# A change to a kernel

A Trainium2 kernel in Tile. Each change is traced through the code before it is run; then its result is given, and at the end why.

## The inputs

From the reference program:

~~~python
kernel_name = 'mk_adaln_d1_jaxref_r4_e0b12a'
_drawn_inputs = setup_inputs
def setup_inputs(seed: int=0):
    np.random.seed(seed)
    _w = jnp.asarray
    def _L0_attn_setup():
        import jax, jax.numpy as jnp
        import numpy as np
        key = jax.random.key(seed)
        k1, k2, k3 = jax.random.split(key, 3)
        N, S, D = (8, 512, 256)
        x = jax.random.normal(k1, (N, S, D), dtype=jnp.float32)
        std = np.sqrt(2.0 / D).astype(np.float32)
        w_lhs = jax.random.normal(k2, (1, 1, D), dtype=jnp.float32) * std
        w_rhs = jax.random.normal(k3, (1, 1, D), dtype=jnp.float32) * std
        return {'x': x, 'w_lhs': w_lhs, 'w_rhs': w_rhs}
    _L0_attn_in = _L0_attn_setup()
    def _L0_ffn_setup():
        import jax, jax.numpy as jnp
        import numpy as np
        HIDDEN = 256
        INTER = 1024
        key = jax.random.key(seed)
        k1, k2, k3, k4, k5 = jax.random.split(key, 5)
        hidden_states = jax.random.normal(k1, (4, 512, HIDDEN), dtype=jnp.float32)
        W1 = jax.random.normal(k2, (HIDDEN, INTER), dtype=jnp.float32) * (1.0 / np.sqrt(HIDDEN))
        b1 = jax.random.normal(k3, (INTER,), dtype=jnp.float32) * 0.02
        W2 = jax.random.normal(k4, (INTER, HIDDEN), dtype=jnp.float32) * (1.0 / np.sqrt(INTER))
        b2 = jax.random.normal(k5, (HIDDEN,), dtype=jnp.float32) * 0.02
        return {'hidden_states': hidden_states, 'W1': W1, 'b1': b1, 'W2': W2, 'b2': b2}
    _L0_ffn_in = _L0_ffn_setup()
    _L0_c = _w((lambda *s: np.random.randn(*s).astype(np.float32) * 0.05)(8, 256))
    _L0_wmod = _w((lambda *s: np.random.randn(*s).astype(np.float32) * 0.05)(256, 6 * 256) * 256 ** (-0.5))
    _d = {'L0_attn_x': _L0_attn_in['x'], 'L0_attn_w_lhs': _L0_attn_in['w_lhs'], 'L0_attn_w_rhs': _L0_attn_in['w_rhs'], 'L0_ffn_W1': _L0_ffn_in['W1'], 'L0_ffn_b1': _L0_ffn_in['b1'], 'L0_ffn_W2': _L0_ffn_in['W2'], 'L0_ffn_b2': _L0_ffn_in['b2'], 'L0_c': _L0_c, 'L0_wmod': _L0_wmod}
    _x0 = _d['L0_attn_x']
    _d['L0_attn_x'] = jax.random.normal(jax.random.fold_in(jax.random.key(seed), 1), (8, 1024, 256), dtype=_x0.dtype)
    del _x0
    return _d
def setup_inputs(seed=0):
    import zlib
    import numpy as np
    out = dict(_drawn_inputs(seed))
    spreads = {}
    factors = {'L0_attn_w_lhs': 8.0, 'L0_attn_w_rhs': 8.0, 'L0_ffn_b1': 8.0, 'L0_ffn_b2': 8.0}
    for name, (base, spread) in spreads.items():
        noise = np.random.default_rng([zlib.crc32(name.encode()), seed]).standard_normal(out[name].shape)
        drawn = base * np.exp(spread * noise) if base else spread * noise
        out[name] = jnp.asarray(drawn.astype(out[name].dtype))
    for name, factor in factors.items():
        out[name] = (out[name] * factor).astype(out[name].dtype)
    return out
~~~

## The kernel

This version passes the check below.

~~~python
from contextlib import ExitStack
import concourse.bass as bass
import concourse.tile as tile
from concourse import bass_isa, mybir
from concourse.bass import ds, ts
from concourse.masks import make_identity
from concourse._compat import with_exitstack
F32 = mybir.dt.float32
F32R = mybir.dt.float32r
AF = mybir.ActivationFunctionType
ALU = mybir.AluOpType
PSUM = bass.MemoryType.PSUM
P = 128
EPS = 1e-5
GATE_MIN = 0.25
@with_exitstack
def adaln_block_kernel(
    ctx: ExitStack,
    tc: tile.TileContext,
    x: bass.AP,
    w_lhs: bass.AP,
    w_rhs: bass.AP,
    W1: bass.AP,
    b1: bass.AP,
    W2: bass.AP,
    b2: bass.AP,
    c: bass.AP,
    wmod: bass.AP,
    out: bass.AP,
):
    nc = tc.nc
    B, S, D = x.shape
    INTER = W1.shape[1]
    ND = D // P
    NI = INTER // P
    H = 512
    NH = S // H
    TH = H // P
    NT = S // P
    G = B * NH
    HW = D + 2
    const = ctx.enter_context(tc.tile_pool(name="const", bufs=1))
    sb = ctx.enter_context(tc.tile_pool(name="sb", bufs=2))
    ps = ctx.enter_context(tc.tile_pool(name="ps", bufs=2, space=PSUM))
    dram = ctx.enter_context(tc.tile_pool(name="dram", bufs=1, space=bass.MemoryType.DRAM))
    def bank(tag, name, bufs):
        return ps.tile([P, H], F32, tag=tag, name=name, bufs=bufs)
    def acc_bank(name):
        return bank("acc", name, 4)
    def tr_bank(name):
        return bank("tr", name, 2)
    def s_tile(name):
        return sb.tile([P, H], F32, tag="s", name=name, bufs=12)
    def row_tile(name):
        return sb.tile([P, D], F32, tag="row", name=name, bufs=4)
    c_sb = row_tile("c_sb")[:B]
    nc.sync.dma_start(out=c_sb, in_=c)
    NV = NI + 2 * ND
    vecs = const.tile([NV, P], F32, name="vecs")
    nc.scalar.dma_start(out=vecs[0:NI, :], in_=b1.rearrange("(k p) -> k p", p=P))
    nc.scalar.dma_start(
        out=vecs[NI : NI + ND, :], in_=w_lhs.rearrange("a b (k p) -> (a b k) p", p=P)
    )
    nc.scalar.dma_start(
        out=vecs[NI + ND : NV, :], in_=w_rhs.rearrange("a b (k p) -> (a b k) p", p=P)
    )
    wm = {}
    def load_wm(n, eng):
        for k in range(ND):
            wm[k, n] = s_tile(f"wm_{k}_{n}")
            eng.dma_start(out=wm[k, n], in_=wmod[ts(k, P), ts(n, H)])
    load_wm(0, nc.sync)
    xl_t = {}
    def load_x(b, g):
        t = sb.tile([P, TH, D], F32, tag="xl", name=f"xl_{b}_{g}", bufs=2)
        nc.sync.dma_start(
            out=t, in_=x[b, ds(g * H, H), :].rearrange("(t p) d -> p t d", p=P)
        )
        xl_t[b, g] = t
    load_x(0, 0)
    load_x(0, 1)
    load_wm(1, nc.scalar)
    load_wm(2, nc.scalar)
    b2_row = const.tile([P, D], F32, name="b2_row")
    nc.scalar.dma_start(out=b2_row, in_=b2.partition_broadcast(P))
    ident = const.tile([P, P], F32, name="ident")
    make_identity(nc, ident)
    neghalf = const.tile([P, TH], F32, name="neghalf")
    nc.gpsimd.memset(neghalf, -0.5)
    den = row_tile("den")[:B]
    nc.scalar.activation(den, c_sb, AF.Exp, scale=-1.0)
    nc.vector.tensor_scalar(den, den, 1.0, None, ALU.add)
    nc.vector.reciprocal(den, den)
    nc.vector.tensor_tensor(den, c_sb, den, ALU.mult)
    pt = tr_bank("pt_c")
    for k in range(ND):
        nc.tensor.transpose(pt[:, ts(k, B)], den[:, ts(k, P)], ident[:B, :B])
    nc.tensor.transpose(pt[:, ds(ND * B, NV)], vecs, ident[:NV, :NV])
    scT = const.tile([P, ND, B], F32, name="scT")
    nc.vector.tensor_copy(scT.rearrange("p k b -> p (k b)"), pt[:, : ND * B])
    cols = const.tile([P, NV], F32, name="cols")
    nc.vector.tensor_copy(cols, pt[:, ds(ND * B, NV)])
    b1_col = lambda i: cols[:, i : i + 1]
    wl_col = lambda k: cols[:, NI + k : NI + k + 1]
    wr_col = lambda k: cols[:, NI + ND + k : NI + ND + k + 1]
    rows_d = dram.tile([6, B, D], F32, name="rows_d")
    def modulation(n):
        pm = acc_bank(f"pm_{n}")
        for k in range(ND):
            nc.tensor.matmul(
                pm[:B, :], lhsT=scT[:, k, :], rhs=wm[k, n], start=(k == 0), stop=(k == ND - 1)
            )
        m = s_tile(f"mod_{n}").rearrange("p (s d) -> p s d", d=D)[:B]
        nc.vector.tensor_copy(m.rearrange("b s d -> b (s d)"), pm[:B, :])
        for j in range(2):
            s, v = 2 * n + j, m[:, j, :]
            if s in (1, 4):
                nc.vector.tensor_scalar(v, v, 1.0, None, ALU.add)
            if s in (2, 5):
                sign = row_tile(f"sign_{s}")[:B]
                neg = row_tile(f"neg_{s}")[:B]
                nc.vector.tensor_scalar(sign, v, 0.0, 2.0, ALU.is_ge, ALU.mult)
                nc.vector.tensor_scalar(sign, sign, -1.0, None, ALU.add)
                nc.vector.tensor_scalar(neg, v, -1.0, None, ALU.mult)
                nc.vector.tensor_tensor(v, v, neg, ALU.max)
                nc.vector.tensor_scalar(v, v, GATE_MIN, None, ALU.max)
                nc.vector.tensor_tensor(v, v, sign, ALU.mult)
            nc.sync.dma_start(out=rows_d[s], in_=v)
    rows_t = {}
    def load_rows(b, which):
        for s in which:
            t = sb.tile([P, D], F32, tag=f"r{s}", name=f"r{s}_{b}", bufs=1 if s < 2 else 2)
            nc.sync.dma_start(out=t, in_=rows_d[s, b : b + 1].partition_broadcast(P))
            rows_t[b, s] = t
    w1h = const.tile([P, ND, INTER], F32R, name="w1h")
    w1l = const.tile([P, ND, INTER], F32R, name="w1l")
    w2h = const.tile([P, NI, D], F32R, name="w2h")
    w2l = const.tile([P, NI, D], F32R, name="w2l")
    def split(hi, lo, src, eng):
        if eng is nc.scalar:
            nc.scalar.copy(hi, src)
        else:
            nc.vector.tensor_copy(hi, src)
        nc.vector.tensor_tensor(lo, src, hi.bitcast(F32), ALU.subtract)
    def load_w1(k, j):
        t = s_tile(f"w1s_{k}_{j}")
        nc.sync.dma_start(out=t, in_=W1[ts(k, P), ts(j, H)])
        split(w1h[:, k, ts(j, H)], w1l[:, k, ts(j, H)], t, nc.scalar)
    def load_w2(j):
        t = s_tile(f"w2s_{j}")
        nc.sync.dma_start(
            out=t.rearrange("p (i d) -> p i d", d=D),
            in_=W2[ds(j * 2 * P, 2 * P), :].rearrange("(i p) d -> p i d", p=P),
        )
        sl = lambda w: w[:, ts(j, 2), :].rearrange("p i d -> p (i d)")
        split(sl(w2h), sl(w2l), t, nc.scalar)
    def norm_stats(mv, src, name):
        st = sb.tile([P, nc.vector.BN_STATS_DIM], F32, tag="st", name=f"st_{name}", bufs=4)
        nc.vector.bn_stats(st, src)
        nc.vector.bn_aggr(mv, st)
    def rstd_of(r, var, n):
        nc.vector.tensor_scalar(r, var, EPS, None, ALU.add)
        nc.gpsimd.tensor_tensor(r, r, neghalf[:, :n], ALU.pow)
    hh = [const.tile([P, HW], F32R, name=f"hh_{t}") for t in range(NT)]
    hl = [const.tile([P, D], F32R, name=f"hl_{t}") for t in range(NT)]
    for t in range(NT):
        nc.gpsimd.memset(hh[t][:, D:HW].bitcast(F32), 1.0)
    h_t, T_t = {}, {}
    def ln1(b, g):
        xl = xl_t[b, g]
        mv = sb.tile([P, TH, 2], F32, tag="mva", name=f"mva_{b}_{g}")
        r = sb.tile([P, TH], F32, tag="ra", name=f"ra_{b}_{g}")
        for t in range(TH):
            norm_stats(mv[:, t, :], xl[:, t, :], f"a{b}_{g}_{t}")
        rstd_of(r, mv[:, :, 1], TH)
        h = sb.tile([P, TH, D], F32, tag="h", name=f"h_{b}_{g}", bufs=2)
        h_t[b, g] = h
        for t in range(TH):
            nc.vector.tensor_scalar(
                h[:, t, :], xl[:, t, :], mv[:, t, 0:1], r[:, t : t + 1],
                ALU.subtract, ALU.mult,
            )
        for t in range(0, TH, 2):
            hp = h[:, t : t + 2, :]
            for s, op in ((1, ALU.mult), (0, ALU.add)):
                row = rows_t[b, s].unsqueeze(1).broadcast_to([P, 2, D])
                nc.gpsimd.tensor_tensor(hp, hp, row, op)
    def transpose_h(b, g, k):
        h = h_t[b, g]
        if k == 0:
            for n in ("lh", "ll", "rh", "rl"):
                T_t[n, b, g] = sb.tile(
                    [P, ND, H], F32R, tag=f"{n}{g}", name=f"{n}_{b}_{g}", bufs=1
                )
        pt = tr_bank(f"pth_{b}_{g}_{k}")
        for t in range(TH):
            nc.tensor.transpose(pt[:, ts(t, P)], h[:, t, ts(k, P)], ident)
        for n, w in (("l", wl_col(k)), ("r", wr_col(k))):
            hi, lo = T_t[n + "h", b, g][:, k, :], T_t[n + "l", b, g][:, k, :]
            nc.scalar.activation(hi, pt, AF.Copy, scale=w)
            nc.vector.scalar_tensor_tensor(
                lo, pt, w, hi.bitcast(F32), ALU.mult, ALU.subtract
            )
    def split_h(b, t):
        src = h_t[b, t // TH][:, t % TH, :]
        split(hh[t][:, :D], hl[t], src, nc.scalar)
    S_t, M_t = {}, {}
    def put(b, g, j, c0, src):
        n = src.shape[1]
        if (b, g, j) not in S_t:
            S_t[b, g, j] = s_tile(f"s_{b}_{g}_{j}")
        nc.scalar.copy(S_t[b, g, j][:, ds(c0, n)], src)
        if (b, g) not in M_t:
            M_t[b, g] = sb.tile([P, H], F32, tag="m", name=f"m_{b}_{g}", bufs=2)
            assert n == H
            nc.vector.tensor_copy(M_t[b, g], src)
        else:
            m = M_t[b, g][:, ds(c0, n)]
            nc.vector.tensor_tensor(m, src, m, ALU.max)
    def score_rows(b, gt, i, gs, c0):
        pa = acc_bank(f"ps_{b}_{gt}_{i}_{gs}")
        o = pa[:, c0:H]
        n = 0
        for k in range(ND):
            for wn, mn in (("rh", "lh"), ("rh", "ll"), ("rl", "lh")):
                nc.tensor.matmul(
                    o,
                    lhsT=T_t[wn, b, gt][:, k, ts(i, P)],
                    rhs=T_t[mn, b, gs][:, k, c0:H],
                    start=(n == 0),
                    stop=(n == 3 * ND - 1),
                )
                n += 1
        return o
    def diagonal(b, g):
        base = g * TH
        for i in range(TH):
            c0 = min(i, TH - 2) * P
            put(b, g, base + i, c0, score_rows(b, g, i, g, c0))
        for i in range(1, TH):
            n = min(i, TH - 2)
            pt = tr_bank(f"pts_{b}_{g}_{i}")
            for q in range(n):
                nc.tensor.transpose(
                    pt[:, ts(q, P)], S_t[b, g, base + q][:, ts(i, P)], ident
                )
            put(b, g, base + i, 0, pt[:, : n * P])
    def scores(b, g):
        if g == 0:
            diagonal(b, 0)
            for i in range(TH):
                put(b, 0, TH + i, 0, score_rows(b, 1, i, 0, 0))
            for i in range(TH):
                pt = tr_bank(f"ptq_{b}_{i}")
                for q in range(TH):
                    nc.tensor.transpose(
                        pt[:, ts(q, P)], S_t[b, 0, TH + q][:, ts(i, P)], ident
                    )
                put(b, 1, i, 0, pt)
        else:
            diagonal(b, 1)
        mb = sb.tile([P, H], F32, tag="mb", name=f"mb_{b}_{g}", bufs=1)
        nc.gpsimd.partition_all_reduce(mb, M_t[b, g], P, bass_isa.ReduceOp.max)
        M_t[b, g, "all"] = mb
    P_t = {}
    def softmax_tile(b, g, j):
        s = S_t[b, g, j]
        nc.gpsimd.tensor_tensor(s, s, M_t[b, g, "all"], ALU.subtract)
        e = acc_bank(f"e_{b}_{g}_{j}")
        nc.scalar.activation(e, s, AF.Exp)
        ph = sb.tile([P, H], F32R, tag="ph", name=f"ph_{b}_{g}_{j}", bufs=NT)
        pl = sb.tile([P, H], F32R, tag="pl", name=f"pl_{b}_{g}_{j}", bufs=NT)
        split(ph, pl, e, nc.scalar)
        P_t[b, g, j] = (ph, pl)
    x2_t, xr_t, h2_t = {}, {}, {}
    def load_xr(b, g, i):
        t = sb.tile([P, D], F32, tag="xr", name=f"xr_{b}_{g}_{i}", bufs=3)
        nc.sync.dma_start(out=t, in_=x[b, ds((g * TH + i) * P, P), :])
        xr_t[b, g, i] = t
    def attend(b, g, i):
        po = acc_bank(f"po_{b}_{g}_{i}")
        for j in range(NT):
            ph, pl = P_t[b, g, j]
            for n, (w, m, wd) in enumerate(((ph, hh, HW), (ph, hl, D), (pl, hh, HW))):
                nc.tensor.matmul(
                    po[:, :wd],
                    lhsT=w[:, ts(i, P)],
                    rhs=m[j][:, :wd],
                    start=(j == 0 and n == 0),
                    stop=(j == NT - 1 and n == 2),
                )
        rl = sb.tile([P, 1], F32, tag="rl", name=f"rl_{b}_{g}_{i}", bufs=4)
        nc.vector.reciprocal(rl, po[:, D : D + 1])
        x2 = sb.tile([P, D], F32, tag="x2", name=f"x2_{b}_{g}_{i}", bufs=7)
        nc.vector.scalar_tensor_tensor(
            x2, po[:, :D], rl, rows_t[b, 2], ALU.mult, ALU.mult
        )
        nc.vector.tensor_tensor(x2, x2, xr_t[b, g, i], ALU.add)
        x2_t[b, g, i] = x2
    def ln2(b, g, i):
        if i == 0:
            h2_t[b, g] = tuple(
                sb.tile([P, ND, H], F32R, tag=f"h2{n}", name=f"h2{n}_{b}_{g}", bufs=1)
                for n in "hl"
            )
        x2 = x2_t[b, g, i]
        mv = sb.tile([P, 2], F32, tag="mvb", name=f"mvb_{b}_{g}_{i}", bufs=4)
        r = sb.tile([P, 1], F32, tag="rb", name=f"rb_{b}_{g}_{i}", bufs=4)
        norm_stats(mv, x2, f"b{b}_{g}_{i}")
        rstd_of(r, mv[:, 1:2], 1)
        xn = row_tile(f"xn_{b}_{g}_{i}")
        nc.vector.scalar_tensor_tensor(
            xn, x2, mv[:, 0:1], rows_t[b, 4], ALU.subtract, ALU.mult
        )
        nc.vector.scalar_tensor_tensor(xn, xn, r, rows_t[b, 3], ALU.mult, ALU.add)
        pt = tr_bank(f"ptx_{b}_{g}_{i}")[:, :D]
        for k in range(ND):
            nc.tensor.transpose(pt[:, ts(k, P)], xn[:, ts(k, P)], ident)
        hi, lo = (h2[:, :, ts(i, P)] for h2 in h2_t[b, g])
        split(hi, lo, pt.rearrange("p (k s) -> p k s", k=ND), nc.scalar)
    def ffn(b, g, hooks):
        hi, lo = h2_t[b, g]
        yb = [bank("y", f"py_{b}_{g}_{i}", 2) for i in range(TH // 2)]
        py = [yb[t // 2][:, ts(t % 2, D)] for t in range(TH)]
        f_t = {}
        def up(i):
            pf = acc_bank(f"pf_{b}_{g}_{i}")
            n = 0
            for k in range(ND):
                for w, m in ((w1h, hi), (w1h, lo), (w1l, hi)):
                    nc.tensor.matmul(
                        pf, lhsT=w[:, k, ts(i, P)], rhs=m[:, k, :],
                        start=(n == 0), stop=(n == 3 * ND - 1),
                    )
                    n += 1
            fh = sb.tile([P, H], F32R, tag="fh", name=f"fh_{b}_{g}_{i}", bufs=3)
            fl = sb.tile([P, H], F32R, tag="fl", name=f"fl_{b}_{g}_{i}", bufs=3)
            nc.scalar.activation(pf, pf, AF.Relu, bias=b1_col(i))
            split(fh, fl, pf, nc.scalar)
            f_t[i] = (fh, fl)
        def down(i):
            fh, fl = f_t[i]
            for t in range(TH):
                for n, (w, m) in enumerate(((fh, w2h), (fh, w2l), (fl, w2h))):
                    nc.tensor.matmul(
                        py[t], lhsT=w[:, ts(t, P)], rhs=m[:, i, :],
                        start=(i == 0 and n == 0 and t % 2 == 0),
                        stop=(i == NI - 1 and n == 2),
                        skip_group_check=True,
                    )
        LAG = 2
        for i in range(NI + LAG):
            if i < NI:
                up(i)
                for hook in hooks.get(i, ()):
                    hook()
            if i >= LAG:
                down(i - LAG)
        last = (b, g) == (B - 1, NH - 1)
        for t in range(TH):
            y = row_tile(f"y_{b}_{g}_{t}")
            x2 = x2_t[b, g, t]
            eng = nc.vector if last else nc.gpsimd
            nc.vector.tensor_tensor(y, py[t], b2_row, ALU.add)
            eng.tensor_tensor(y, y, rows_t[b, 5], ALU.mult)
            eng.tensor_tensor(x2, x2, y, ALU.add)
            nc.sync.dma_start(out=out[b, ds((g * TH + t) * P, P), :], in_=x2)
    modulation(0)
    load_rows(0, (0, 1))
    modulation(1)
    modulation(2)
    load_rows(0, (2, 3, 4, 5))
    for g in range(NH):
        ln1(0, g)
        for k in range(ND):
            transpose_h(0, g, k)
    for t in range(NT):
        split_h(0, t)
    for k in range(ND):
        for j in range(INTER // H):
            load_w1(k, j)
    for j in range(NI // 2):
        load_w2(j)
    scores(0, 0)
    for i in range(TH):
        load_xr(0, 0, i)
    for j in range(NT):
        softmax_tile(0, 0, j)
    for i in range(TH):
        attend(0, 0, i)
        ln2(0, 0, i)
    for q in range(G):
        b, g = divmod(q, NH)
        nxt = divmod(q + 1, NH) if q + 1 < G else None
        hooks = {i: [] for i in range(NI)}
        def at(i, f, *a):
            hooks[i].append(lambda: f(*a))
        if nxt:
            scores(*nxt)
            for i in range(TH):
                load_xr(*nxt, i)
            for j in range(NT):
                at(j, softmax_tile, *nxt, j)
        if g == 0 and b + 1 < B:
            load_x(b + 1, 0)
            load_x(b + 1, 1)
            load_rows(b + 1, (0, 1))
            at(1, ln1, b + 1, 0)
            at(4, transpose_h, b + 1, 0, 0)
            at(5, transpose_h, b + 1, 0, 1)
            at(4, ln1, b + 1, 1)
        if g == NH - 1 and b + 1 < B:
            load_rows(b + 1, (2, 3, 4, 5))
            for t in range(NT):
                at(t, split_h, b + 1, t)
        ffn(b, g, hooks)
        if nxt:
            for i in range(TH):
                attend(*nxt, i)
                ln2(*nxt, i)
                if g == 0 and b + 1 < B and i in (1, 2):
                    transpose_h(b + 1, 1, i - 1)
_INS = [
    "L0_attn_x",
    "L0_attn_w_lhs",
    "L0_attn_w_rhs",
    "L0_ffn_W1",
    "L0_ffn_b1",
    "L0_ffn_W2",
    "L0_ffn_b2",
    "L0_c",
    "L0_wmod",
]
def kernel(**inputs):
    import numpy as _np
    import concourse.bacc as _bacc
    import concourse.tile as _tile
    from concourse import mybir as _mybir
    from concourse.bass_utils import run_bass_kernel_spmd as _run
    nc = _bacc.Bacc("TRN2", target_bir_lowering=False, num_devices=1)
    arrays, args = {}, []
    for name in _INS:
        a = _np.ascontiguousarray(inputs[name])
        arrays[f"in_{name}_dram"] = a
        args.append(
            nc.dram_tensor(
                f"in_{name}_dram", a.shape, _mybir.dt.from_np(a.dtype), kind="ExternalInput"
            ).ap()
        )
    shape = tuple(inputs["L0_attn_x"].shape)
    args.append(nc.dram_tensor("out_0_dram", shape, F32, kind="ExternalOutput").ap())
    with _tile.TileContext(nc, schedule_with_timeline_sim=True) as tc:
        adaln_block_kernel(tc, *args)
    r = _run(nc, [arrays], core_ids=[0])
    return r.results[0]["out_0_dram"]
~~~

## The check

Each version is built for the chip and then run in the instruction-level simulator with its race detector on. The run must end, and the outputs must be finite and agree with the reference within bounds. A version can fail by a data race, a semaphore race, a deadlock, NaN or inf, wrong values, a read of memory that it has not written, or a refusal by the build. The simulator fills memory that was never written with NaN and refuses most reads of bytes that still belong to an earlier tile. Tile gives a tile its slot at its first write; tiles of one tag take their slots in the order in which the code first writes them, while other ready work may be reordered; a deadlock over slots is found when the kernel is built.

## Change 1, to the kernel above

~~~diff
--- before.py
+++ after.py
@@ -165,26 +165,28 @@
     hl = [const.tile([P, D], F32R, name=f"hl_{t}") for t in range(NT)]
     for t in range(NT):
         nc.gpsimd.memset(hh[t][:, D:HW].bitcast(F32), 1.0)
-    h_t, T_t = {}, {}
-    def ln1(b, g):
+    h_t, T_t, st_t = {}, {}, {}
+    def ln1_stats(b, g):
         xl = xl_t[b, g]
         mv = sb.tile([P, TH, 2], F32, tag="mva", name=f"mva_{b}_{g}")
         r = sb.tile([P, TH], F32, tag="ra", name=f"ra_{b}_{g}")
         for t in range(TH):
             norm_stats(mv[:, t, :], xl[:, t, :], f"a{b}_{g}_{t}")
         rstd_of(r, mv[:, :, 1], TH)
-        h = sb.tile([P, TH, D], F32, tag="h", name=f"h_{b}_{g}", bufs=2)
-        h_t[b, g] = h
-        for t in range(TH):
+        st_t[b, g] = (mv, r)
+        h_t[b, g] = sb.tile([P, TH, D], F32, tag="h", name=f"h_{b}_{g}", bufs=2)
+    def ln1_apply(b, g, j):
+        mv, r = st_t[b, g]
+        h = h_t[b, g]
+        for t in range(2 * j, 2 * j + 2):
             nc.vector.tensor_scalar(
-                h[:, t, :], xl[:, t, :], mv[:, t, 0:1], r[:, t : t + 1],
+                h[:, t, :], xl_t[b, g][:, t, :], mv[:, t, 0:1], r[:, t : t + 1],
                 ALU.subtract, ALU.mult,
             )
-        for t in range(0, TH, 2):
-            hp = h[:, t : t + 2, :]
-            for s, op in ((1, ALU.mult), (0, ALU.add)):
-                row = rows_t[b, s].unsqueeze(1).broadcast_to([P, 2, D])
-                nc.gpsimd.tensor_tensor(hp, hp, row, op)
+        hp = h[:, ds(2 * j, 2), :]
+        for s, op in ((1, ALU.mult), (0, ALU.add)):
+            row = rows_t[b, s].unsqueeze(1).broadcast_to([P, 2, D])
+            nc.gpsimd.tensor_tensor(hp, hp, row, op)
     def transpose_h(b, g, k):
         h = h_t[b, g]
         if k == 0:
@@ -232,42 +234,46 @@
                 )
                 n += 1
         return o
-    def diagonal(b, g):
+    def mirror(bank_of, name, src, c0, n, dst):
+        pt = bank_of(f"{name}_{c0}")
+        for q in range(n):
+            nc.tensor.transpose(pt[:, ts(q, P)], S_t[src[q]][:, ts(c0, P)], ident)
+        put(*dst, 0, pt[:, : n * P])
+    def scores(b, g):
         base = g * TH
+        steps = []
+        def direct(gt, i, c0):
+            put(b, g, gt * TH + i, c0, score_rows(b, gt, i, g, c0))
         for i in range(TH):
-            c0 = min(i, TH - 2) * P
-            put(b, g, base + i, c0, score_rows(b, g, i, g, c0))
+            steps.append(lambda i=i: direct(g, i, min(i, TH - 2) * P))
+        if g == 0:
+            for i in range(TH):
+                steps.append(lambda i=i: direct(1, i, 0))
         for i in range(1, TH):
-            n = min(i, TH - 2)
-            pt = tr_bank(f"pts_{b}_{g}_{i}")
-            for q in range(n):
-                nc.tensor.transpose(
-                    pt[:, ts(q, P)], S_t[b, g, base + q][:, ts(i, P)], ident
-                )
-            put(b, g, base + i, 0, pt[:, : n * P])
-    def scores(b, g):
+            src = [(b, g, base + q) for q in range(TH)]
+            steps.append(
+                lambda i=i: mirror(
+                    tr_bank, f"pts_{b}_{g}", src, i, min(i, TH - 2), (b, g, base + i)
+                )
+            )
         if g == 0:
-            diagonal(b, 0)
             for i in range(TH):
-                put(b, 0, TH + i, 0, score_rows(b, 1, i, 0, 0))
-            for i in range(TH):
-                pt = tr_bank(f"ptq_{b}_{i}")
-                for q in range(TH):
-                    nc.tensor.transpose(
-                        pt[:, ts(q, P)], S_t[b, 0, TH + q][:, ts(i, P)], ident
-                    )
-                put(b, 1, i, 0, pt)
-        else:
-            diagonal(b, 1)
+                src = [(b, 0, TH + q) for q in range(TH)]
+                steps.append(
+                    lambda i=i: mirror(acc_bank, f"ptq_{b}", src, i, TH, (b, 1, i))
+                )
+        return steps
+    def column_max(b, g):
         mb = sb.tile([P, H], F32, tag="mb", name=f"mb_{b}_{g}", bufs=1)
         nc.gpsimd.partition_all_reduce(mb, M_t[b, g], P, bass_isa.ReduceOp.max)
         M_t[b, g, "all"] = mb
     P_t = {}
-    def softmax_tile(b, g, j):
+    def shift(b, g, j):
         s = S_t[b, g, j]
         nc.gpsimd.tensor_tensor(s, s, M_t[b, g, "all"], ALU.subtract)
+    def expo(b, g, j):
         e = acc_bank(f"e_{b}_{g}_{j}")
-        nc.scalar.activation(e, s, AF.Exp)
+        nc.scalar.activation(e, S_t[b, g, j], AF.Exp)
         ph = sb.tile([P, H], F32R, tag="ph", name=f"ph_{b}_{g}_{j}", bufs=NT)
         pl = sb.tile([P, H], F32R, tag="pl", name=f"pl_{b}_{g}_{j}", bufs=NT)
         split(ph, pl, e, nc.scalar)
@@ -289,91 +295,110 @@
                     start=(j == 0 and n == 0),
                     stop=(j == NT - 1 and n == 2),
                 )
+        x2_t[b, g, i, "o"] = po
+    def residual(b, g, i):
+        po = x2_t[b, g, i, "o"]
         rl = sb.tile([P, 1], F32, tag="rl", name=f"rl_{b}_{g}_{i}", bufs=4)
-        nc.vector.reciprocal(rl, po[:, D : D + 1])
-        x2 = sb.tile([P, D], F32, tag="x2", name=f"x2_{b}_{g}_{i}", bufs=7)
-        nc.vector.scalar_tensor_tensor(
-            x2, po[:, :D], rl, rows_t[b, 2], ALU.mult, ALU.mult
-        )
-        nc.vector.tensor_tensor(x2, x2, xr_t[b, g, i], ALU.add)
+        x2 = sb.tile([P, D], F32, tag="x2", name=f"x2_{b}_{g}_{i}", bufs=9)
+        mv = sb.tile([P, 2], F32, tag="mvb", name=f"mvb_{b}_{g}_{i}", bufs=4)
+        r = sb.tile([P, 1], F32, tag="rb", name=f"rb_{b}_{g}_{i}", bufs=4)
         x2_t[b, g, i] = x2
-    def ln2(b, g, i):
+        st_t[b, g, i] = (mv, r)
+        return [
+            lambda: nc.vector.reciprocal(rl, po[:, D : D + 1]),
+            lambda: nc.vector.scalar_tensor_tensor(
+                x2, po[:, :D], rl, rows_t[b, 2], ALU.mult, ALU.mult
+            ),
+            lambda: nc.vector.tensor_tensor(x2, x2, xr_t[b, g, i], ALU.add),
+            lambda: norm_stats(mv, x2, f"b{b}_{g}_{i}"),
+            lambda: rstd_of(r, mv[:, 1:2], 1),
+        ]
+    def ln2_apply(b, g, i):
+        mv, r = st_t[b, g, i]
+        xn = row_tile(f"xn_{b}_{g}_{i}")
+        st_t[b, g, i, "x"] = xn
+        return [
+            lambda: nc.vector.scalar_tensor_tensor(
+                xn, x2_t[b, g, i], mv[:, 0:1], rows_t[b, 4], ALU.subtract, ALU.mult
+            ),
+            lambda: nc.vector.scalar_tensor_tensor(
+                xn, xn, r, rows_t[b, 3], ALU.mult, ALU.add
+            ),
+        ]
+    def ln2_transpose(b, g, i):
         if i == 0:
             h2_t[b, g] = tuple(
                 sb.tile([P, ND, H], F32R, tag=f"h2{n}", name=f"h2{n}_{b}_{g}", bufs=1)
                 for n in "hl"
             )
-        x2 = x2_t[b, g, i]
-        mv = sb.tile([P, 2], F32, tag="mvb", name=f"mvb_{b}_{g}_{i}", bufs=4)
-        r = sb.tile([P, 1], F32, tag="rb", name=f"rb_{b}_{g}_{i}", bufs=4)
-        norm_stats(mv, x2, f"b{b}_{g}_{i}")
-        rstd_of(r, mv[:, 1:2], 1)
-        xn = row_tile(f"xn_{b}_{g}_{i}")
-        nc.vector.scalar_tensor_tensor(
-            xn, x2, mv[:, 0:1], rows_t[b, 4], ALU.subtract, ALU.mult
-        )
-        nc.vector.scalar_tensor_tensor(xn, xn, r, rows_t[b, 3], ALU.mult, ALU.add)
+        xn = st_t[b, g, i, "x"]
         pt = tr_bank(f"ptx_{b}_{g}_{i}")[:, :D]
         for k in range(ND):
             nc.tensor.transpose(pt[:, ts(k, P)], xn[:, ts(k, P)], ident)
         hi, lo = (h2[:, :, ts(i, P)] for h2 in h2_t[b, g])
         split(hi, lo, pt.rearrange("p (k s) -> p k s", k=ND), nc.scalar)
-    def ffn(b, g, hooks):
+    f_t, y_t = {}, {}
+    def up(b, g, i):
         hi, lo = h2_t[b, g]
-        yb = [bank("y", f"py_{b}_{g}_{i}", 2) for i in range(TH // 2)]
-        py = [yb[t // 2][:, ts(t % 2, D)] for t in range(TH)]
-        f_t = {}
-        def up(i):
-            pf = acc_bank(f"pf_{b}_{g}_{i}")
-            n = 0
-            for k in range(ND):
-                for w, m in ((w1h, hi), (w1h, lo), (w1l, hi)):
-                    nc.tensor.matmul(
-                        pf, lhsT=w[:, k, ts(i, P)], rhs=m[:, k, :],
-                        start=(n == 0), stop=(n == 3 * ND - 1),
-                    )
-                    n += 1
-            fh = sb.tile([P, H], F32R, tag="fh", name=f"fh_{b}_{g}_{i}", bufs=3)
-            fl = sb.tile([P, H], F32R, tag="fl", name=f"fl_{b}_{g}_{i}", bufs=3)
-            nc.scalar.activation(pf, pf, AF.Relu, bias=b1_col(i))
-            split(fh, fl, pf, nc.scalar)
-            f_t[i] = (fh, fl)
-        def down(i):
-            fh, fl = f_t[i]
-            for t in range(TH):
-                for n, (w, m) in enumerate(((fh, w2h), (fh, w2l), (fl, w2h))):
-                    nc.tensor.matmul(
-                        py[t], lhsT=w[:, ts(t, P)], rhs=m[:, i, :],
-                        start=(i == 0 and n == 0 and t % 2 == 0),
-                        stop=(i == NI - 1 and n == 2),
-                        skip_group_check=True,
-                    )
-        LAG = 2
-        for i in range(NI + LAG):
-            if i < NI:
-                up(i)
-                for hook in hooks.get(i, ()):
-                    hook()
-            if i >= LAG:
-                down(i - LAG)
+        pf = acc_bank(f"pf_{b}_{g}_{i}")
+        n = 0
+        for k in range(ND):
+            for w, m in ((w1h, hi), (w1h, lo), (w1l, hi)):
+                nc.tensor.matmul(
+                    pf, lhsT=w[:, k, ts(i, P)], rhs=m[:, k, :],
+                    start=(n == 0), stop=(n == 3 * ND - 1),
+                )
+                n += 1
+        fh = sb.tile([P, H], F32R, tag="fh", name=f"fh_{b}_{g}_{i}", bufs=3)
+        fl = sb.tile([P, H], F32R, tag="fl", name=f"fl_{b}_{g}_{i}", bufs=3)
+        f_t[b, g, i] = (fh, fl)
+        return pf
+    def activate(b, g, i, pf):
+        fh, fl = f_t[b, g, i]
+        nc.scalar.activation(pf, pf, AF.Relu, bias=b1_col(i))
+        split(fh, fl, pf, nc.scalar)
+    def down(b, g, i):
+        if i == 0:
+            y_t[b, g] = [bank("y", f"py_{b}_{g}_{t}", 2) for t in range(TH // 2)]
+        fh, fl = f_t[b, g, i]
+        for t in range(TH):
+            for n, (w, m) in enumerate(((fh, w2h), (fh, w2l), (fl, w2h))):
+                nc.tensor.matmul(
+                    y_t[b, g][t // 2][:, ts(t % 2, D)],
+                    lhsT=w[:, ts(t, P)],
+                    rhs=m[:, i, :],
+                    start=(i == 0 and n == 0 and t % 2 == 0),
+                    stop=(i == NI - 1 and n == 2),
+                    skip_group_check=True,
+                )
+    def finish(b, g, t):
         last = (b, g) == (B - 1, NH - 1)
-        for t in range(TH):
-            y = row_tile(f"y_{b}_{g}_{t}")
-            x2 = x2_t[b, g, t]
-            eng = nc.vector if last else nc.gpsimd
-            nc.vector.tensor_tensor(y, py[t], b2_row, ALU.add)
-            eng.tensor_tensor(y, y, rows_t[b, 5], ALU.mult)
-            eng.tensor_tensor(x2, x2, y, ALU.add)
-            nc.sync.dma_start(out=out[b, ds((g * TH + t) * P, P), :], in_=x2)
+        y = row_tile(f"y_{b}_{g}_{t}")
+        x2 = x2_t[b, g, t]
+        nc.vector.tensor_tensor(y, y_t[b, g][t // 2][:, ts(t % 2, D)], b2_row, ALU.add)
+        nc.vector.tensor_tensor(y, y, rows_t[b, 5], ALU.mult)
+        (nc.vector if last else nc.gpsimd).tensor_tensor(x2, x2, y, ALU.add)
+        nc.sync.dma_start(out=out[b, ds((g * TH + t) * P, P), :], in_=x2)
+    def run(*lists):
+        for n in range(max(len(x) for x in lists)):
+            for x in lists:
+                if n < len(x):
+                    x[n]()
+    LAG = 2
+    KEEP = 2
     modulation(0)
     load_rows(0, (0, 1))
     modulation(1)
     modulation(2)
     load_rows(0, (2, 3, 4, 5))
     for g in range(NH):
-        ln1(0, g)
+        ln1_stats(0, g)
+        for j in range(TH // 2):
+            ln1_apply(0, g, j)
         for k in range(ND):
             transpose_h(0, g, k)
+    run(scores(0, 0))
+    column_max(0, 0)
     for t in range(NT):
         split_h(0, t)
     for k in range(ND):
@@ -381,45 +406,83 @@
             load_w1(k, j)
     for j in range(NI // 2):
         load_w2(j)
-    scores(0, 0)
     for i in range(TH):
         load_xr(0, 0, i)
     for j in range(NT):
-        softmax_tile(0, 0, j)
-    for i in range(TH):
-        attend(0, 0, i)
-        ln2(0, 0, i)
-    for q in range(G):
-        b, g = divmod(q, NH)
+        shift(0, 0, j)
+        expo(0, 0, j)
+    SUBS = {1: (0,), 2: (1, 2), 3: (3,), 4: (4, 5), 5: (6,), 6: (7,)}
+    EXPS = {2: (0,), 3: (1,), 4: (2, 3), 5: (4,), 6: (5, 6), 7: (7,)}
+    prev = None
+    for q in range(-1, G):
+        cur = divmod(q, NH) if q >= 0 else None
         nxt = divmod(q + 1, NH) if q + 1 < G else None
-        hooks = {i: [] for i in range(NI)}
-        def at(i, f, *a):
-            hooks[i].append(lambda: f(*a))
+        nb = cur[0] + 1 if cur else 0
+        first = cur is not None and cur[1] == 0 and nb < B
+        second = cur is not None and cur[1] == NH - 1 and nb < B
+        if cur:
+            if first:
+                load_x(nb, 0)
+                load_x(nb, 1)
+                load_rows(nb, (0, 1))
+            if second:
+                load_rows(nb, (2, 3, 4, 5))
+            for i in range(NI):
+                pf = up(*cur, i)
+                if nxt:
+                    for j in SUBS.get(i, ()):
+                        shift(*nxt, j)
+                    for j in EXPS.get(i, ()):
+                        expo(*nxt, j)
+                    if 2 <= i < 2 + TH:
+                        load_xr(*nxt, i - 2)
+                if prev and i < 2:
+                    for t in range(2 * i, 2 * i + 2):
+                        finish(*prev, t)
+                if first:
+                    if i in (0, 4):
+                        ln1_stats(nb, i // 4)
+                    if i in (2, 3):
+                        ln1_apply(nb, 0, i - 2)
+                    if i in (6, 7):
+                        ln1_apply(nb, 1, i - 6)
+                    if i in (4, 5):
+                        transpose_h(nb, 0, i - 4)
+                if second:
+                    split_h(nb, i)
+                activate(*cur, i, pf)
+                if LAG <= i < NI + LAG - KEEP:
+                    down(*cur, i - LAG)
+            for i in range(NI - LAG, NI - KEEP):
+                down(*cur, i)
+        after = []
         if nxt:
-            scores(*nxt)
-            for i in range(TH):
-                load_xr(*nxt, i)
-            for j in range(NT):
-                at(j, softmax_tile, *nxt, j)
-        if g == 0 and b + 1 < B:
-            load_x(b + 1, 0)
-            load_x(b + 1, 1)
-            load_rows(b + 1, (0, 1))
-            at(1, ln1, b + 1, 0)
-            at(4, transpose_h, b + 1, 0, 0)
-            at(5, transpose_h, b + 1, 0, 1)
-            at(4, ln1, b + 1, 1)
-        if g == NH - 1 and b + 1 < B:
-            load_rows(b + 1, (2, 3, 4, 5))
-            for t in range(NT):
-                at(t, split_h, b + 1, t)
-        ffn(b, g, hooks)
-        if nxt:
+            two = divmod(q + 2, NH) if q + 2 < G else None
             for i in range(TH):
                 attend(*nxt, i)
-                ln2(*nxt, i)
-                if g == 0 and b + 1 < B and i in (1, 2):
-                    transpose_h(b + 1, 1, i - 1)
+                if i >= 2:
+                    ln2_transpose(*nxt, i - 2)
+                if first and i < ND:
+                    transpose_h(nb, 1, i)
+                run(residual(*nxt, i), ln2_apply(*nxt, i - 1) if i else [])
+            run(ln2_apply(*nxt, TH - 1))
+            if two:
+                after = scores(*two)
+        if cur:
+            for i in range(NI - KEEP, NI):
+                down(*cur, i)
+        if nxt:
+            for f in after[:2]:
+                f()
+            ln2_transpose(*nxt, TH - 2)
+            for f in after[2:]:
+                f()
+            ln2_transpose(*nxt, TH - 1)
+            if after:
+                column_max(*two)
+        prev = cur
+    for t in range(TH):
+        finish(*prev, t)
 _INS = [
     "L0_attn_x",
     "L0_attn_w_lhs",
@@ -449,7 +512,9 @@
         )
     shape = tuple(inputs["L0_attn_x"].shape)
     args.append(nc.dram_tensor("out_0_dram", shape, F32, kind="ExternalOutput").ap())
-    with _tile.TileContext(nc, schedule_with_timeline_sim=True) as tc:
-        adaln_block_kernel(tc, *args)
+    E = _mybir.EngineType
+    with _tile.TileContext(nc) as tc:
+        with tc.manual_schedule(engines={E.PE, E.Activation, E.DVE, E.Pool}):
+            adaln_block_kernel(tc, *args)
     r = _run(nc, [arrays], core_ids=[0])
     return r.results[0]["out_0_dram"]
~~~

### Trace

1. The diff, in order.
- `ln1` becomes `ln1_stats` and `ln1_apply(b, g, j)`; tags "mva", "ra", "h" unchanged.
- `diagonal` and `scores` become `mirror` plus a `scores` that returns a list of lambdas. Tags "s", "m" and banks "tr", "acc" are touched. The half-to-half mirrors move from "tr" to "acc".
- `column_max`, `shift` and `expo` are split out of `scores` and `softmax_tile`.
- `attend` is split into `attend` and `residual`; `ln2` into `ln2_apply` and `ln2_transpose`; "x2" goes from 7 to 9 slots.
- `ffn` becomes `up`, `activate`, `down` and `finish`; one multiply moves from GpSimd to VectorE.
- The prologue runs `scores(0, 0)` and `column_max` before `load_w1` and `load_w2`; before, it ran after them.
- The main loop is rewritten with the tables `SUBS` and `EXPS`.
- The context adds `tc.manual_schedule(engines={E.PE, E.Activation, E.DVE, E.Pool})` and drops the timeline scheduling. By its name and arguments, the four compute engines keep the order written.

2. ln1. `st_t[b, g] = (mv, r)` is stored before `ln1_apply` reads it. In the main loop, i=0 runs the stats for half 0, i=2,3 the apply, and i=4,5 the transposes; i=4 runs the stats for half 1 and i=6,7 its apply. The half-1 transposes come during the attends. Each reader follows its writer, so there is no fault here.

3. Space, since "x2" grows by 2048 B. Const: vecs 512, b2_row 1024, ident 512, three small tiles about 160, w1 and w2 32768, hh 8256, hl 8192: 51424 B. Pool sb: s 24576, row 4096, xl 8192, r0 and r1 2048, r2 to r5 8192, st/mva/ra 256, h 8192, eight T tiles 32768, m 4096, mb 2048, ph and pl 32768, xr 3072, x2 9216, rl/mvb/rb 384, h2 8192, fh and fl 12288: 160384 B. The total is 211808 B against about 212992 B (208 KiB, the usable size the Trainium skill's SBUF page gives). It fits by about 1.1 KiB. PSUM stays at 4 + 2 + 2 banks.

4. The lambdas in `scores`. `steps.append(lambda i=i: mirror(tr_bank, f"pts_{b}_{g}", src, i, ...))` binds `i` as a default, but `src` is read from the enclosing function when the lambda runs. Is `src` rebound before that? For g=0 the later loop executes `src = [(b, 0, TH + q) for q in range(TH)]` while the list is still being built, and `run(scores(0, 0))` calls the lambdas only after the return. So the diagonal mirrors with i=1,2,3 transpose S[b,0,4+q] instead of S[b,0,q]. For i=1 the block in columns 0 to 127 of S[0,0,1] becomes the transpose of block (4, 1), not of block (0, 1). The tiles exist, so the values are finite but wrong. For g=1 the second loop does not run, and `src` is (b,1,4+q), which is correct. This would be a value fault for every batch.

5. `put` for the first writes. For g=0, i=0 has c0=0, so n=512 and `assert n == H` holds. M(b,1) is first written by the mirrors into (b,1,i), also with n=512. Every source key exists. No build assertion is met.

6. Tag "s" in the prologue, 12 slots. The order of first writes is: wm, 6 tiles; mod, 3 tiles; then `scores(0, 0)`. Its tiles: `direct(0, i)` makes S[0,0,0..3], `direct(1, i)` makes S[0,0,4..7], and the mirrors to `(b, 1, i)` make S[0,1,0..3]. That is 12 tiles. The wm and mod tiles are released after `modulation` and its stores to `rows_d`, so the 12 score tiles can obtain all 12 slots.

7. What comes next in the code on that tag? `load_w1(0, 0)` takes `t = s_tile(f"w1s_{k}_{j}")` and its DMA writes it first. It is the 13th tile wanting a slot while S[0,0,0..7] and S[0,1,0..3] are held. When does one of them leave? S[0,0,0] is last read in `nc.scalar.activation(e, S_t[b, g, j], AF.Exp)` of `expo(0, 0, 0)`, after the subtraction in `shift(0, 0, 0)`. S[0,1,0..3] live until `expo(0, 1, j)`, later still. The mirrors do not end any of these lives, because each tile is still shifted and exponentiated.

8. Could `expo(0, 0, 0)` run ahead of the weight load? The written order is `load_w1` (four), `load_w2` (four), `load_xr`, then `shift` and `expo`. `load_w1` calls `split(..., t, nc.scalar)`, which issues `nc.scalar.copy(hi, src)` on ScalarE. Under the manual schedule ScalarE keeps this order, and the Trainium skill's PSUM page says the ScalarE queue is strict FIFO. So the copy of w1s_0_0 stands ahead of the exponential of S[0,0,0] on the same engine.

9. The cycle: the copy waits for the DMA into w1s_0_0; the DMA waits for an "s" slot; the slot waits for the exponential of some S[0,0,j]; that exponential stands behind the copy on ScalarE. VectorE is caught too, since `nc.vector.tensor_tensor(lo, src, ...)` waits on the same tile. GpSimd could carry out the shifts, but a shift frees nothing. Nothing outside the four engines frees a score tile, since no DMA on the sync queue reads one. In the earlier version the eight weight tiles were loaded before `scores(0, 0)`, and only their own splits had to precede reuse. Moving the scores ahead closes the cycle, at the first weight load.

10. The remaining places, briefly. `run(residual(...), ln2_apply(...))` interleaves by index, with `rstd_of` for tile i-1 done in the previous call, so `r` is written before `ln2_apply` reads it. `up` allocates fh and fl, `activate` writes them, and `down` lags by two with three slots: up to i=7, `down` reaches 5, and KEEP leaves 6 and 7 held, which two of the three slots cover. `finish(*prev, t)` at i=0,1 reads "y" before the next `down(.., 0)` at i=2, so its two banks return in time. The multiply moved to VectorE takes two SBUF operands, both starting at partition 0.

11. Ranking. Step 9 gives a wait cycle that holds on every order the manual schedule permits, and a deadlock over slots is found at build. Step 4 gives wrong values, but only if the kernel ran. The space sum of step 3 fits, so no refusal precedes it. The remaining doubt is whether the manual schedule would move ScalarE work after all; then step 4 would give wrong values. The forecast is a deadlock over the "s" slots between `load_w1` and `expo(0, 0, ...)`.

Verdict before the run: it deadlocks (chance of passing: 2 in 100).

### Result

The version deadlocked.

~~~text
DeadlockException: Deadlock detected!
Tile xr_0_0_3_470 (needed by I-471, InstDMACopy from kernel.py::284) is waiting for a slot of tag 'xr' of pool 'sb' (bufs=3); all of that tag's slots are held by xr_0_0_0_464, xr_0_0_1_466, xr_0_0_2_468.
Tile r3_2_2672 (needed by I-2673, InstDMACopy from kernel.py::133) is waiting for a slot of tag 'r3' of pool 'sb' (bufs=2); all of that tag's slots are held by r3_0_186, r3_1_1440.
Tile r2_2_2670 (needed by I-2671, InstDMACopy from kernel.py::133) is waiting for a slot of tag 'r2' of pool 'sb' (bufs=2); all of that tag's slots are held by r2_0_184, r2_1_1438.
Tile r4_2_2674 (needed by I-2675, InstDMACopy from kernel.py::133) is waiting for a slot of tag 'r4' of pool 'sb' (bufs=2); all of that tag's slots are held by r4_0_188, r4_1_1442.
Tile r5_2_2676 (needed by I-2677, InstDMACopy from kernel.py::133) is waiting for a slot of tag 'r5' of pool 'sb' (bufs=2); all of that tag's slots are held by r5_0_190, r5_1_1444.
Tile xl_2_0_1978 (needed by I-1979, InstDMACopy from kernel.py::76) is waiting for a slot of tag 'xl' of pool 'sb' (bufs=2); all of that tag's slots are held by xl_1_0_766, xl_1_1_768.
Tile r0_2_1982 (needed by I-1983, InstDMACopy from kernel.py::133) is waiting for a slot of tag 'r0' of pool 'sb' (bufs=1); all of that tag's slots are held by r0_1_770.
Tile r1_2_1984 (needed by I-1985, InstDMACopy from kernel.py::133) is waiting for a slot of tag 'r1' of pool 'sb' (bufs=1); all of that tag's slots are held by r1_1_772.
Tile w1s_0_0_432 (needed by I-433, InstDMACopy from kernel.py::147) is waiting for a slot of tag 's' of pool 'sb' (bufs=12); all of that tag's slots are held by s_0_0_0_293, s_0_0_1_304, s_0_0_2_314, s_0_0_3_324, s_0_0_4_334, s_0_0_5_344, s_0_0_6_354, s_0_0_7_364, s_0_1_0_386, s_0_1_1_395, s_0_1_2_403, s_0_1_3_411.
If the tiles on a line above must be live at the same time, raise bufs= for their tag or give some of them another tag.
  line 516, in kernel: with _tile.TileContext(nc) as tc:
~~~

## Trying a fix

Steps 7 to 9 found it: `w1s_0_0_432` waits for an "s" slot while `s_0_0_0_293` through `s_0_1_3_411` hold all 12. The early `run(scores(0, 0))` set it off. Weight loads must precede it. Step 4's late-bound `src` needs binding too.

~~~diff
--- before.py
+++ after.py
@@ -253,5 +253,5 @@
             src = [(b, g, base + q) for q in range(TH)]
             steps.append(
-                lambda i=i: mirror(
+                lambda i=i, src=src: mirror(
                     tr_bank, f"pts_{b}_{g}", src, i, min(i, TH - 2), (b, g, base + i)
                 )
@@ -398,6 +398,4 @@
         for k in range(ND):
             transpose_h(0, g, k)
-    run(scores(0, 0))
-    column_max(0, 0)
     for t in range(NT):
         split_h(0, t)
@@ -407,4 +405,6 @@
     for j in range(NI // 2):
         load_w2(j)
+    run(scores(0, 0))
+    column_max(0, 0)
     for i in range(TH):
         load_xr(0, 0, i)
~~~

Each weight tile is released by its own split before twelve score tiles need slots. In the loop at most 12 "s", 8 "x2" and 3 "fh" tiles are live. The diagonal mirrors keep their own sources. No space is added, though roughly 1 KiB remains free. "xr" still asks for four tiles of three slots, with the fourth DMA on the unconstrained sync queue. That and a hidden ordering fault are the risks; a pass is likely. Chance of passing: 80 in 100.

The patched version passed the check.

The pass confirms the two mends together; neither was run alone, and the patched version was not run on a chip. The patch cures the slot cycle. It gives up the part of the change that ran the scores ahead of `split_h` and the weight loads.

"Weight loads must precede it" is too strong: the slots of tag "pl", empty until `expo`, could also have staged them. The `ptq` lambda binds `src` late too, harmlessly, and could be bound likewise.

## Why change 1 failed

The rule that decides the case comes from the code and the message: all slots of a tag are held, and every release stands behind the waiter's consumer on one engine that keeps its order. Before the change, the weight tiles came ahead of `scores(0, 0)`, and each was released by its own split.

The second fault, found in step 4 and not run in the failing version, has a rule of Python: a lambda reads an enclosing name when it is called, so a list built first and run later sees the last value bound.

On a chip. The build stops while the instructions are being ordered, so no program exists and nothing reaches a chip.

The trace in hindsight. Steps 7 to 9 decided it.

In step 3 "hh 8256" is false, and with it the sums 51424 B and 211808 B and the margin of about 1.1 KiB. Each hh tile is 258 × 4 = 1032 B, padded to 1056 B, so eight take 8448 B. The total is 212000 B, leaving about 800 B of about 212,800 B; it still fits.

The late-bound `src` of step 4 is a real fault by the code; the patched version does not have it, since the diagonal mirrors bind `src=src`.

Steps 1, 8 and 11 took the effect of `manual_schedule` from its name. The result supports that for ScalarE and settles the doubt left in step 11.

To carry over. When a producer of long-lived tiles is moved ahead of other users of its tag under a fixed engine order, count the slots it fills. If none is left for the next tile of the tag, check that some release does not have to wait for that tile's consumer; a release on the consumer's own engine must stand before it.
